# A change to a kernel

A Trainium2 kernel in raw Bass. Each change is traced through the code before it is run; then its result is given, and at the end why.

## The inputs

From the reference program:

~~~python
kernel_name = 'mk_gnn_resnorm_d1_gnn_r8_71a1ea'
~~~

The reference program's inputs, by name, type and shape:

~~~text
x: float32 [12500, 16]
src: int32 [400000]
dst: int32 [400000]
edge_attr_13: float32 [400000, 13]
L0_gnn_fnet_w1: float32 [13, 32]
L0_gnn_fnet_b1: float32 [32]
L0_gnn_fnet_w2: float32 [32, 256]
L0_gnn_fnet_b2: float32 [256]
L0_gnn_gru_w_ih: float32 [48, 16]
L0_gnn_gru_w_hh: float32 [48, 16]
L0_gnn_gru_b_ih: float32 [48]
L0_gnn_gru_b_hh: float32 [48]
~~~

## The kernel

This version passes the check below. Parts that the changes do not touch are left out, as marked.

~~~python
from contextlib import ExitStack
import concourse.bass as bass
from concourse import mybir
P = 128
BANK = 512
F32 = mybir.dt.float32
I32 = mybir.dt.int32
U32 = mybir.dt.uint32
ALU = mybir.AluOpType
ACT = mybir.ActivationFunctionType
AX_X = mybir.AxisListType.X
WIN = 10
SPAN = 144
XWIN = 64
TPB = 16
BPS = 4
TPS = TPB * BPS
HT = BPS * 2
HPS = TPS // HT
TSETS = 2
TQ = TPB // TSETS
STEPS_OF = HPS // TSETS
BPR = 2
QUADS = 4
QS = 32
CNT = 32
ONES = 32
SPLIT = 4
AHEAD = 2 * BPS
CHUNK = 12
# ... lines 31 to 37 stand in the diff
PARTS = 2
LOW_BITS = 12
AR = 25
KB = 4
I16 = mybir.dt.int16
F32R = mybir.dt.float32r
def pe_tiles(rnd, k):
    first, some = sum(BY_PE[rnd][:k]), BY_PE[rnd][k]
    return [(first + j, sum(GT[:k + 1]) - some + j, HT * (k + 1) - some + j) for j in range(some)]
def gnn_program(nc, x, x_t, src_tiles, src_pe_rows, src_pe_cols, dst_rows, dst_tiles, ef_t, w1_diag, w2_io, w2_oi,
                ih_t, hh_t, gate_b, b2, out):
    N, C = x.shape
    NSUP = dst_rows.shape[0]
# ... lines 51 to 55 left out
    CA = C + 1
# ... lines 57 to 59 left out
    TPR = TPB * BPR
    NT = NSUP * TPS
    PAIRS = NSUP // 2
    GROUP = TQ * WIN
    Q = N // QUADS
    KP = N // (KB * AR)
    RP = 125
    RJ = Q // RP
    ROUNDS = 2
    JW = BANK // P
    STEPS = [(RP * j, RP * min(JW, RJ - j), j, min(JW, RJ - j)) for j in range(0, RJ, JW)]
    GW = RP * JW
    NS = len(STEPS)
    assert KP * KB * AR == N and KP <= P
    assert NSUP % 2 == 1 and NSUP <= P and N % QUADS == 0 and Q % RP == 0 and C == 16
    assert (NSUP - 1) * TPS < EDGE_TILES <= NT and HA == 33
    def is_real(s, at):
        return not isinstance(s, int) or s * TPS + (at % BPS) * TPB + at // BPS < EDGE_TILES
# ... lines 78 to 80 left out
    def pool_places(rnd, s, k):
        made = 0 if isinstance(s, int) and s == 0 else BY_PE[rnd][k]
        return [at for at in range(k * HT, (k + 1) * HT - made) if is_real(s, at)]
    def landed(rnd, i, par, k):
        buf, _ = ring(rnd, i, par)
        earlier = sum(len(pool_places(r, s, k)) for r in range(rnd) for s in range(NSUP)
                      if ring(r, s // 2, s % 2)[0] == buf)
        usual = HT - BY_PE[rnd][k]
        first = len(pool_places(rnd, 0, k)) - usual if par == 0 else 0
        last = len(pool_places(rnd, NSUP - 1, k)) - usual if isinstance(i, int) and i == PAIRS else 0
        return i * (16 * usual) + 16 * (earlier + usual + first + last)
    def keys_use(rnd, i, par):
        buf, use = ring(rnd, i, par)
        return use - sum(ring(r, 0, 0)[0] == buf for r in range(rnd + 1))
    def pe_total(rnd):
# ... lines 96 to 103 stand in the diff
    low_d = nc.dram_tensor("low_d", [NR, BPR], F32, kind="Internal").ap()
    key_d = nc.dram_tensor("key_d", [NSUP, TG * P], I16, kind="Internal").ap()
    h_d = nc.dram_tensor("h_d", [NSUP, P, TPS * HA], F32, kind="Internal").ap()
    deg_d = nc.dram_tensor("deg_d", [N], F32, kind="Internal").ap()
    shift_d = nc.dram_tensor("shift_d", [TQ, NR, 2 * BPR], F32, kind="Internal").ap()
    with ExitStack() as ctx:
# ... lines 110 to 119 left out
        mask = sb("mask", [GROUP, TQ])
# ... lines 121 to 126 left out
        iota = sb("iota", [P, SPAN])
        lane = sb("lane", [GROUP, 1])
# ... lines 129 to 135 left out
        perm = sb("perm", [NR, TQ, 2 * BPR])
# ... lines 137 to 141 left out
        xg = sb("xg", [P, 2, TPS, CA])
        rel = sb("rel", [P, NT])
        fan = sb("fan", [P, 2, HT, C, WIN])
        shared = sb("shared", [P, 8 * GW + QUADS * RJ * C])
        pev = shared[:, 0:C * TPB * WIN].rearrange("p (i t n) -> p i t n", i=C, n=WIN)
        hot_sb = shared[:, 3000:3000 + TSETS * BPS * GROUP].rearrange("p (j b t n) -> p j b t n", j=TSETS, b=BPS, n=WIN)
        own = shared[0:GROUP, 3640:3640 + 2 * CA * TQ]
        near_tmp, far_tmp = (shared[:, lo:lo + CHUNK * TPB] for lo in (3920, 4120))
        picked = shared[:, 4320:4320 + 3 * C * AR].rearrange("p (m c a) -> p m c a", m=3, a=AR)
        agg_sb = sb("agg_sb", [P, TPB * WIN])
        agg_t = sb("agg_t", [GROUP, 2, 2 * BPS, CNT + 1])
        slot_of = sb("slot_of", [GROUP, NSUP * 2 * BPS])
        place = sb("place", [GROUP, 2 * BPS, SPAN])
# ... lines 155 to 166 left out
        parts = sb("parts", [P, PARTS, KB, AR * C], F32R)
        src_hot = sb("src_hot", [P, 2, KB, max(GT) * P], F32R)
        neg_key = sb("neg_key", [P, KB])
        at_hot = sb("at_hot", [P, TG, AR])
# ... lines 171 to 188 left out
        stages = (acc_all[0:KP, TPR * P:], h_flat[0:KP, :])
        nodes_f = [t[:, 0:KB * AR * C] for t in stages]
        upper_f = [t[:, KB * AR * C:KB * AR * C + BANK] for t in stages]
        nodes_part = [parts[0:KP, m].rearrange("p k w -> p (k w)") for m in range(PARTS)]
# ... lines 193 to 198 left out
        rows = spare[0:RP, 8 * GW:8 * GW + QUADS * RJ * C].rearrange(
            "p (q j c) -> p q j c", q=QUADS, j=RJ)
        cent = fan[:].rearrange("p k a b c -> p (k a b c)")[0:RP, 0:QUADS * RJ * C].rearrange(
            "p (q j c) -> p q j c", q=QUADS, j=RJ)
# ... lines 203 to 211 stand in the diff
        hot = ps_all[:, 7 * BANK + SPAN:7 * BANK + SPAN + 2 * HT * WIN].rearrange(
            "p (k t n) -> p k t n", k=2, n=WIN)
# ... lines 214 to 220 stand in the diff
        s_dst = sem("s_dst")
        s_dst_nat = sem("s_dst_nat")
        s_base = sem("s_base")
        s_base_d = sem("s_base_d")
# ... lines 225 to 239 left out
        s_xg = [[sem(f"s_xg{m}_{k}") for k in range(HPS)] for m in range(2)]
# ... lines 241 to 246 left out
        s_at_hot = sem("s_at_hot")
        s_src_far = sem("s_src_far")
        s_src_hot = sem("s_src_hot")
        s_g = sem("s_g")
        s_picked = sem("s_picked")
        s_xg_pe = sem("s_xg_pe")
# ... lines 253 to 258 left out
        s_own = sem("s_own")
        s_own_cut = sem("s_own_cut")
        s_sums = sem("s_sums")
# ... lines 262 to 266 left out
        s_agg = sem("s_agg")
        s_agg_sb = sem("s_agg_sb")
        s_turn = sem("s_turn")
        s_agg_t = sem("s_agg_t")
        s_place = sem("s_place")
        s_sc = sem("s_sc")
        s_add = sem("s_add")
        s_super = sem("s_super")
# ... lines 275 to 307 left out
        def node_rows(table, c):
            off, w, _, jn = STEPS[c]
            return table.rearrange("(q n) c -> q n c", q=QUADS)[:, off:off + w, :].rearrange(
                "q (p j) c -> p q (j c)", j=jn)
        def step_rows(t, c):
            _, _, j, jn = STEPS[c]
            return t[:, :, j:j + jn, :]
        def step_bank(c):
            jn = STEPS[c][3]
            lo = TR_BANK0 + (c % 2) * BANK
# ... lines 318 to 320 left out
        def for_supers(eng, emit, many=1):
# ... lines 322 to 330 left out
        def is_first(i, par):
            return isinstance(i, int) and i == 0 and par == 0
        def is_last(i):
            return isinstance(i, int) and i == PAIRS
        def wait_pos(eng, s, value):
            if not (isinstance(value, int) and value <= 0):
                eng.wait_ge(s, value)
        @block.sync
        def _(sp):
            for rnd in range(ROUNDS):
                def emit(i, par, rnd=rnd):
                    sup = 2 * i + par
                    done = rnd * NSUP + sup - 1
                    buf, _ = ring(rnd, i, par)
                    wait_pos(sp, s_super, done)
# ... lines 346 to 352 left out
                    if is_first(i, par) and rnd == 0:
                        sp.dma_start(src_row.bitcast(I32), src_pe_rows).then_inc(s_src, 16)
                        sp.dma_start(src_col.bitcast(I32), src_pe_cols).then_inc(s_src, 16)
                        sp.dma_start(nodes_f[0],
                                     x.rearrange("(p n) c -> p (n c)", p=KP)).then_inc(s_node, 16)
# ... lines 358 to 360 left out
                    if not is_last(i):
                        wait_pos(sp, s_src_hot, pe_total(rnd) if is_first(i, par) else pe_count(rnd, sup, 0))
                        sp.dma_start(keys[:, 1 - buf, :],
                                     key_d[bass.ds(sup + 1, 1), :].to_broadcast([P, TG * P])).then_inc(
# ... lines 365 to 378 left out
                    if is_first(i, par) and rnd > 0:
                        sp.wait_ge(s_g, pe_total(rnd))
                        sp.wait_ge(s_table, 16 * NS * rnd)
                        sp.dma_start(nodes_f[1],
                                     table2.rearrange("(p n) c -> p (n c)", p=KP)).then_inc(s_node, 16)
                for_supers(sp, emit)
                if rnd == 0:
                    for q in range(QUADS):
                        lo = QS * q + C
                        sp.dma_start(mh[lo:lo + C, 0:Q], x_t[:, q * Q:(q + 1) * Q]).then_inc(s_mh, 16)
                    sp.wait_ge(s_relu, NSUP * HPS)
                    last_buf, _ = ring(0, PAIRS, 0)
                    sp.dma_start(h_d[NSUP - 1], h_sb[:, last_buf].rearrange("p t k -> p (t k)")).then_inc(s_h_out[last_buf], 16)
                    sp.wait_ge(s_end, 1)
                    sp.dma_start(deg_d.unsqueeze(0), acc[CNT:CNT + 1, 0:N]).then_inc(s_deg_d, 16)
                    sp.wait_ge(s_deg_d, 16)
                    for q in range(QUADS):
# ... lines 396 to 398 left out
                        sp.dma_start(deg[q * 8 + NS - 1:q * 8 + NS, 0:Q - whole],
                                     deg_d[q * Q + whole:(q + 1) * Q].unsqueeze(0)).then_inc(s_deg, 16)
            sp.wait_ge(s_super, ROUNDS * NSUP - 1)
# ... lines 402 to 410 left out
        def _(pool):
# ... lines 412 to 421 left out
            for rnd in range(ROUNDS):
# ... lines 423 to 425 left out
                def emit(i, par, rnd=rnd, rows_of=rows_of):
# ... lines 427 to 429 left out
                    wait_pos(pool, s_super, rnd * NSUP + sup - 1)
# ... lines 431 to 441 left out
                if rnd == ROUNDS - 1:
                    pool.wait_ge(s_rstd, 1)
                    pool.tensor_tensor(rows[:, :, SPLIT * JW:], cent[:, :, SPLIT * JW:],
                                       stat[:, 0, :, SPLIT * JW:].unsqueeze(3).to_broadcast(
                                           [RP, QUADS, RJ - SPLIT * JW, C]), ALU.mult).then_inc(s_y_pool, 1)
                if rnd < ROUNDS - 1:
# ... lines 448 to 451 left out
                    pool.memset(acc[:, N:N + SPAN], 0.0).then_inc(s_zero, 1)
        @block.scalar
        def _(act):
# ... lines 455 to 462 left out
            for t in range(1, TQ):
                act.dma_start(lane[t * WIN:(t + 1) * WIN, :], lane[0:WIN, :]).then_inc(s_lane, 16)
# ... lines 465 to 470 left out
            act.dma_start(base_b, base_d.rearrange("r t -> (r t)").unsqueeze(0)
                          .to_broadcast([P, NT])).then_inc(s_base_b, 16)
            act.dma_start(low_b, low_d.rearrange("r t -> (r t)").unsqueeze(0)
                          .to_broadcast([P, NBLK])).then_inc(s_base_b, 16)
# ... lines 475 to 478 left out
            act.dma_start(meta[0:1, 0:2 * NBLK], meta_d.rearrange("k n -> (k n)").unsqueeze(0)).then_inc(s_meta, 16)
            for t in range(TQ):
                act.dma_start(slot_of[t * WIN:(t + 1) * WIN, :],
                              shift_d[t].rearrange("r g -> (r g)").unsqueeze(0)
                              .to_broadcast([WIN, NSUP * 2 * BPS])).then_inc(s_slot, 16)
            act.wait_ge(s_fill, FILLED_GRU)
            for q in range(QUADS):
                lo = QS * q
# ... lines 487 to 495 left out
            def keep_products(sup, k):
                act.wait_ge(s_p, sup * HPS + k + 1)
                act.copy(pev[:, :, 2 * k:2 * k + 2, :].rearrange("p i u n -> p u i n"),
                         ps_p[k % 2][:, 0:2 * C * WIN].rearrange("p (u i n) -> p u i n", u=2, i=C)).then_inc(s_pev, 1)
            def keep_agg(sup):
                act.wait_ge(s_agg, sup + 1)
                act.copy(agg_sb[:], ps_agg[:, 0:TPB * WIN]).then_inc(s_agg_sb, 1)
            def keep_turned(sup, buf):
                act.wait_ge(s_turn, sup + 1)
                act.copy(agg_t[:, buf].rearrange("p (b j) c -> p j b c", j=TSETS)[:, :, :, 0:C],
                         ps_agg[0:GROUP, 0:TSETS * BPS * C].rearrange("p (j b c) -> p j b c", j=TSETS, c=C)).then_inc(
                             s_agg_t, 1)
            def src_hots(rnd, i, par, s, k):
                buf, use = ring(rnd, i, par)
                first, some = sum(GT[:k + 1]) - BY_PE[rnd][k], BY_PE[rnd][k]
                if k == 0:
                    act.wait_ge(s_keys[buf], 16 * keys_use(rnd, i, par))
                if k > 1:
                    act.wait_ge(s_g, pe_count(rnd, s, sum(BY_PE[rnd][:k - 1])))
                else:
                    wait_pos(act, s_g, pe_count(rnd, s, 0) - (1 - k) * (0 if isinstance(s, int) and s == 1 else BY_PE[rnd][HPS - 1]))
                for kb in range(KB):
                    act.activation(src_hot[:, k % 2, kb, 0:some * P], keys[:, buf, first * P:(first + some) * P],
                                   ACT.Abs, bias=neg_key[:, kb:kb + 1]).then_inc(s_src_far, 1)
                act.wait_ge(s_src_far, KB * (HPS * (rnd * (NSUP - 1) + s - 1) + k + 1))
                hot_of = src_hot[:, k % 2, :, 0:some * P]
                act.activation(hot_of, hot_of.bitcast(F32), ACT.Relu, bias=1.0, scale=-1.0).then_inc(s_src_hot, some)
            def pack(rnd, c):
                off, w, _, _ = STEPS[c]
                act.wait_ge(s_mixed, rnd * NS + c + 1)
                for q in range(QUADS):
                    last = act.copy(mh[QS * q:QS * q + C, off:off + w], ps_mix[QS * q:QS * q + C, 0:w])
                last.then_inc(s_pack, 1)
# ... lines 529 to 541 left out
            act.copy(acc_all[0:CNT + 1, :], iota[0:CNT + 1, 0:1].to_broadcast([CNT + 1, N + SPAN])).then_inc(s_acc, 1)
            act.wait_ge(s_key_d, 16)
            act.wait_ge(s_iota, 3)
            for rnd in range(ROUNDS):
                def emit(i, par, rnd=rnd):
                    sup = rnd * NSUP + 2 * i + par
                    buf, _ = ring(rnd, i, par)
                    for k in range(HPS):
                        if k == 0 and not is_last(i):
# ... lines 551 to 565 stand in the diff
                keep_turned(rnd * NSUP + NSUP - 1, last_buf)
                act.wait_ge(s_gru, 16 * GRU_LOADS)
                act.activation(warm[:], bias[:, 0:1], ACT.Sigmoid)
                act.wait_ge(s_end, rnd + 1)
                pack(rnd, 0)
                pack(rnd, 1)
                for c, (off, w, _, _) in enumerate(STEPS):
# ... lines 573 to 576 left out
                    act.activation(r_q[:, c % 2, 0:w], ps_all[:, R_BANK:R_BANK + w], ACT.Sigmoid,
                                   bias=bias_rz[:, 0:1])
                    act.activation(z_q[:, c % 2, 0:w], ps_all[:, Z_BANK:Z_BANK + w], ACT.Sigmoid,
# ... lines 580 to 597 left out
        def _(pe):
            pe.wait_ge(s_net, 16 * NET_LOADS)
            def hidden(rnd, i, par, sup, k):
                buf, use = ring(rnd, i, par)
                if k == 0:
                    pe.wait_ge(s_ef[buf], 16 * use)
# ... lines 604 to 617 stand in the diff
                pe.wait_ge(s_fan, sup * HPS + k + 1)
                wait_pos(pe, s_pev, sup * HPS + k - 1)
                for u in range(2):
                    for b in range(BPS):
                        last = pe.matmul(
                            ps_p[k % 2][b * HID:(b + 1) * HID, u * C * WIN:(u + 1) * C * WIN],
# ... lines 624 to 649 stand in the diff
                                     pev[:, i].rearrange("p t n -> p (t n)"), start=(i < 2), stop=(i >= C - 2))
# ... lines 651 to 668 stand in the diff
                                         place[:, 2 * b + j, :], start=(j == 0), stop=(j == 1))
                last.then_inc(s_sc, 1)
            for k in range(HPS):
                hidden(0, 0, 0, 0, k)
# ... lines 673 to 678 left out
            for rnd in range(ROUNDS):
                if rnd > 0:
                    pe.wait_ge(s_rows, NS * rnd)
                def emit(i, par, rnd=rnd):
                    s = 2 * i + par
                    sup = rnd * NSUP + s
                    buf, _ = ring(rnd, i, par)
                    if rnd == 0:
                        pe.wait_ge(s_relu, (sup + 1) * HPS)
# ... lines 688 to 712 stand in the diff
                        with pe.Fori(0, BPS) as b:
                            n_x = pe.value_load(meta[0:1, bass.ds(s * BPS + b + NBLK, 1)],
                                                min_val=0, max_val=N // XWIN + 1)
                            with pe.If(n_x > 0):
                                with pe.Fori(0, TPB):
# ... lines 718 to 724 left out
                                    with pe.Fori(0, n_x):
                                        pe.reg_add(sums_x, sums_x, 1)
                                        pe.wait_ge(s_hot_x, sums_x)
                                        pe.matmul(ps_x[0:CNT + 1, P + WC:P + WC + XWIN], msg_x[:], hot_x[:],
# ... lines 729 to 739 stand in the diff
                pe.wait_ge(s_gru, 16 * GRU_LOADS)
                pe.wait_ge(s_relu, NSUP * HPS)
                pe.wait_ge(s_agg_t, (rnd + 1) * NSUP)
                def transposes(c):
                    off, w, _, jn = STEPS[c]
# ... lines 745 to 747 left out
                    for j in range(jn):
                        col = TR_BANK0 + (c % 2) * BANK + j * P
                        nodes = mh[:, off:off + w].rearrange("c (p j) -> c j p", j=jn)[:, j, :]
                        last = pe.matmul(ps_all[0:RP, col:col + P], nodes,
                                         (ident if rnd < ROUNDS - 1 else center)[:], start=True, stop=True)
                    last.then_inc(s_tr, 1)
# ... lines 754 to 758 left out
                def combine(c):
                    off, w, _, _ = STEPS[c]
                    if c == 0:
                        pe.wait_ge(s_mix, 1)
                        pe.wait_ge(s_add, (rnd + 1) * NSUP * BPS)
                    else:
                        pe.wait_ge(s_pack, rnd * NS + c)
                    for q in range(QUADS):
                        last = pe.matmul(ps_mix[QS * q:QS * q + C, 0:w], mix[:], acc[0:2 * C, q * Q + off:q * Q + off + w],
                                         start=True, stop=True)
                    last.then_inc(s_mixed, 1)
# ... lines 770 to 772 left out
                for c, (off, w, _, _) in enumerate(STEPS):
# ... lines 774 to 779 left out
                    def gate(g, lo, both=mh[:, off:off + w], w=w):
                        return pe.matmul(ps_all[:, lo:lo + w], gate_w[:, g, :], both, start=True, stop=True)
# ... lines 782 to 795 left out
        def _(dve):
# ... lines 797 to 813 left out
            dve.tensor_reduce(lo_hi[:, 0, :], by_tile, AX_X, ALU.min).then_inc(s_tab, 1)
            dve.tensor_reduce(lo_hi[:, 1, :], by_tile, AX_X, ALU.max).then_inc(s_tab, 1)
# ... lines 816 to 818 left out
            dve.tensor_reduce(low[:], by_block(lo_hi[:, 0, :]), AX_X, ALU.min).then_inc(s_tab, 1)
# ... lines 820 to 846 left out
            dve.tensor_reduce(meta_w[:, 1, :], by_block(far_i), AX_X, ALU.max).then_inc(s_tab, 1)
# ... lines 848 to 873 left out
            def relative(lo, hi):
# ... lines 875 to 885 left out
                link(dve.tensor_tensor(cut(rel).rearrange("p (s t b) -> p s b t", t=TPB, b=BPS),
                                       near_of.rearrange("p (s b t) -> p s b t", t=TPB, b=BPS),
                                       more.rearrange("p (s b t) -> p s b t", t=TPB, b=BPS), ALU.add))
            relative(0, AHEAD)
            dve.wait_ge(s_meta, 16)
            dve.tensor_reduce(meta[0:1, 2 * NBLK:2 * NBLK + NSUP],
                              meta[0:1, NBLK:2 * NBLK].rearrange("a (s b) -> a s b", b=BPS), AX_X,
                              ALU.max).then_inc(s_more, 1)
            dve.wait_ge(s_more, 1)
            dve.wait_ge(s_slot, 16 * TQ)
            dve.wait_ge(s_lane, 16 * (TQ - 1))
            link(dve.tensor_scalar(slot_of[:], slot_of[:], lane[:, 0:1], None, ALU.add))
# ... lines 898 to 900 left out
            dve.tensor_reduce(mask[:], ident[0:GROUP, 0:GROUP].rearrange("p (t n) -> p t n", n=WIN), AX_X, ALU.add)
            dve.tensor_tensor(fold[:], ident[:, 0:BPS * C], ident[:, BPS * C:2 * BPS * C], ALU.add)
# ... lines 903 to 908 left out
            near = iota_ps[:, 0:WIN].unsqueeze(1).to_broadcast([P, HT, WIN])
            def one_hot(rnd, s, k):
                wait_pos(dve, s_hot_sb, (rnd * NSUP + s) * HPS + (k - 1))
                dve.tensor_tensor(hot[:, k % 2], near,
                                  rel[:, bass.ds(s * TPS + k * HT, HT)].unsqueeze(2).to_broadcast([P, HT, WIN]),
                                  ALU.is_equal).then_inc(s_hot, 1)
            def spread(rnd, i, par, sup, k):
                buf, _ = ring(rnd, i, par)
# ... lines 917 to 919 left out
                if not is_first(i, par):
                    dve.wait_ge(s_xg_pe, pe_count(rnd, 2 * i + par, sum(BY_PE[rnd][:k + 1])))
                dve.tensor_tensor(fan[:, k % 2],
                                  xg[:, buf, k * HT:(k + 1) * HT, 0:C].unsqueeze(3).to_broadcast([P, HT, C, WIN]),
                                  hot[:, k % 2].unsqueeze(2).to_broadcast([P, HT, C, WIN]),
                                  ALU.mult).then_inc(s_fan, 1)
            def keep_hot(k):
# ... lines 927 to 968 stand in the diff
                                  slot_of[:, bass.ds(s * 2 * BPS, 2 * BPS)].unsqueeze(2).to_broadcast(
                                      [GROUP, 2 * BPS, SPAN]),
                                  ALU.is_equal).then_inc(s_place, 1)
            def add_windows(rnd, s, sup, pair):
                rows_out = CNT + 1 if rnd == 0 else 2 * C
                for b in (2 * pair, 2 * pair + 1):
                    start = dve.value_load(meta[0:1, bass.ds(s * BPS + b, 1)], min_val=0, max_val=N)
                    if b % 2 == 0:
                        dve.wait_ge(s_sc, 2 * sup + pair + 1)
                    wait_pos(dve, s_add, sup * BPS + b)
                    window = acc[0:rows_out, bass.ds(start, SPAN)]
                    dve.tensor_tensor(window, window, ps_window(b)[0:rows_out, :], ALU.add).then_inc(s_add, 1)
            for rnd in range(ROUNDS):
# ... lines 982 to 985 left out
                def emit(i, par, rnd=rnd):
                    s = 2 * i + par
                    sup = rnd * NSUP + s
                    buf, _ = ring(rnd, i, par)
                    for k in range(HPS):
                        spread(rnd, i, par, sup, k)
                        if k + 1 < HPS:
                            one_hot(rnd, s, k + 1)
                        elif not is_last(i):
# ... lines 995 to 1019 stand in the diff
                                relative(lo, min(NBLK, lo + CHUNK))
# ... lines 1021 to 1030 stand in the diff
                                          min_val=0, max_val=N // XWIN + 1)
                    with dve.If(more > 0):
                        if rnd == 0:
                            dve.wait_ge(s_relu, (sup + 1) * HPS)
                        else:
# ... lines 1036 to 1038 left out
                        with dve.Fori(0, BPS) as b:
                            n_x = dve.value_load(meta[0:1, bass.ds(s * BPS + b + NBLK, 1)],
                                                 min_val=0, max_val=N // XWIN + 1)
                            with dve.If(n_x > 0):
                                start = dve.value_load(meta[0:1, bass.ds(s * BPS + b, 1)],
                                                       min_val=0, max_val=N)
                                with dve.Fori(0, TPB) as t:
# ... lines 1046 to 1048 left out
                                    dve.tensor_copy(x_x[:], xg[:, buf, bass.ds(t * BPS + b, 1), 0:C].rearrange(
# ... lines 1050 to 1056 left out
                                    dve.tensor_tensor(
                                        prod_x[:], ps_x[:, P:P + WC].rearrange("p (o i) -> p o i", o=C),
                                        x_x[:].unsqueeze(1).to_broadcast([P, C, C]), ALU.mult)
                                    dve.drain()
                                    dve.tensor_reduce(msg_x[:, 0:C], prod_x[:], AX_X, ALU.add)
                                    dve.drain()
                                    dve.reg_mov(start_x, start)
                                    with dve.Fori(0, n_x):
                                        dve.tensor_scalar(rel_x[:], rel_x[:], -float(XWIN), None, ALU.add)
                                        dve.drain()
                                        dve.tensor_tensor(hot_x[:], iota[:, 0:XWIN],
                                                          rel_x[:].to_broadcast([P, XWIN]), ALU.is_equal)
# ... lines 1069 to 1072 left out
                                        window = acc[:, bass.ds(at_x, XWIN)]
                                        dve.tensor_tensor(window, window,
                                                          ps_x[0:CNT + 1, P + WC:P + WC + XWIN], ALU.add)
                                        dve.drain()
                                        dve.reg_add(start_x, start_x, XWIN)
                    dve.drain().then_inc(s_super, 1)
# ... lines 1079 to 1082 left out
                if rnd == ROUNDS - 1:
                    dve.wait_ge(s_xrows, 16 * NS)
                    link(dve.tensor_reduce(stat[:, 0], xrows, AX_X, ALU.add))
                    link(dve.tensor_scalar(stat[:, 0], stat[:, 0], 1.0 / C, None, ALU.mult))
# ... lines 1087 to 1094 stand in the diff
                rows_out = CNT + 1 if rnd == 0 else 2 * C
                for b in range(BPS):
                    if b % 2 == 0:
# ... lines 1098 to 1104 stand in the diff
                    off, w, _, _ = STEPS[c]
                    both = mh[:, off:off + w]
                    dve.wait_ge(s_pack, rnd * NS + c + 1)
                    dve.wait_ge(s_share, rnd * NS + c + 1)
                    dve.tensor_tensor(both, both, ps_inv[:, 0:w], ALU.mult).then_inc(s_norm, 1)
                def before_n(c):
# ... lines 1111 to 1114 left out
                    link(dve.scalar_tensor_tensor(out=t, in0=ps_all[:, HN_BANK:HN_BANK + w],
                                                  scalar=bias[:, 5:6], in1=r, op0=ALU.add, op1=ALU.mult))
                    dve.tensor_tensor(t, t, ps_all[:, IN_BANK:IN_BANK + w], ALU.add).then_inc(s_pre, 1)
                def new_h(c):
                    off, w, _, _ = STEPS[c]
# ... lines 1120 to 1122 left out
                    link(dve.tensor_tensor(t, t, z, ALU.mult))
                    dve.tensor_tensor(h, n, t, ALU.add).then_inc(s_new, 1)
                def residual(c):
                    dve.wait_ge(s_tr, rnd * NS + c + 1)
                    dve.tensor_tensor(step_rows(cent, c), step_bank(c), step_rows(xrows, c), ALU.add).then_inc(s_rows, 1)
                def deviation(c):
                    _, _, j, jn = STEPS[c]
                    dve.wait_ge(s_sq, c + 1)
                    dve.tensor_reduce(stat[:, 0, :, j:j + jn], step_rows(rows, c), AX_X, ALU.add).then_inc(s_var, 1)
                if rnd == 0:
# ... lines 1133 to 1135 left out
                    link(dve.tensor_tensor(bias_rz[:], bias[:, 0:2], bias[:, 3:5], ALU.add))
                    for q in range(QUADS):
                        lo = QS * q
                        dve.tensor_copy(share[:, :, lo:lo + C],
                                        ident[0:ONES + 1, q * 8:q * 8 + NS].unsqueeze(2).to_broadcast([ONES + 1, NS, C]))
                        dve.tensor_copy(share[:, :, lo + C:lo + 2 * C],
                                        ident[0:ONES + 1, ONES:ONES + 1].unsqueeze(2).to_broadcast([ONES + 1, NS, C]))
                    by_quad = ident[:].rearrange("p (q t c) -> p q t c", q=QUADS, c=C)
                    link(dve.tensor_reduce(center[:, 0:QUADS], by_quad[:, :, 1, :], AX_X, ALU.add))
                    link(dve.tensor_scalar(spread_of[:], center[:, 0:QUADS], -1.0 / C, None, ALU.mult))
# ... lines 1146 to 1171 left out
            dve.tensor_tensor(rows[:, :, 0:SPLIT * JW], cent[:, :, 0:SPLIT * JW],
                              stat[:, 0, :, 0:SPLIT * JW].unsqueeze(3).to_broadcast([RP, QUADS, SPLIT * JW, C]),
                              ALU.mult).then_inc(s_y, 1)
def kernel(x, src, dst, edge_attr_13, L0_gnn_fnet_w1, L0_gnn_fnet_b1, L0_gnn_fnet_w2, L0_gnn_fnet_b2,
# ... lines 1176 to 1181 left out
    N, C = x.shape
# ... lines 1183 to 1186 left out
    NSUP = -(-E // SE)
# ... lines 1188 to 1227 left out
~~~

## The check

Each version is built for the chip and then run in the instruction-level simulator with its race detector on. The run must end, and the outputs must be finite and agree with the reference within bounds. A version can fail by a data race, a semaphore race, a deadlock, NaN or inf, wrong values, a read of memory that it has not written, or a refusal by the build. The simulator fills memory that was never written with NaN and refuses most reads of bytes that still belong to an earlier tile.

## Change 1, to the kernel above

~~~diff
--- before.py
+++ after.py
@@ -31,7 +31,7 @@
 LN_EPS = 1e-5
 BY_PE = ((3, 3, 3, 3, 3, 2, 3, 2), (3, 3, 3, 3, 3, 3, 3, 2))
 LEAD = 3
-LATE, EARLY = 0, 2
+OWN_OF = ((0, (0,)), (0, (1,)), (0, (2, 3)), (1, (0, 1)), (1, (2, 3)))
 PE_PAIRS = 7
 GT = [max(r[k] for r in BY_PE) for k in range(HPS)]
 TG = sum(GT)
@@ -96,8 +96,9 @@
         return (NSUP - 1) * sum(sum(BY_PE[r]) for r in range(rnd))
     def pe_count(rnd, s, n):
         return pe_total(rnd) + (s - 1) * sum(BY_PE[rnd]) + n
-    def pe_slot(rnd, par, n):
-        return ((par + 1) * sum(BY_PE[rnd]) + n) % 2
+    def slot_free(rnd, k, j):
+        back = 1 if BY_PE[rnd][k - 1] > j else 2
+        return sum(BY_PE[rnd][:k - back]) + j if k >= back else sum(BY_PE[rnd][:k - back]) - sum(BY_PE[rnd]) + j
     table2 = nc.dram_tensor("h_rows", [N, C], F32, kind="Internal").ap()
     meta_d = nc.dram_tensor("meta_d", [2, NBLK], I32, kind="Internal").ap()
     base_d = nc.dram_tensor("base_d", [NR, TPR], F32, kind="Internal").ap()
@@ -203,9 +204,10 @@
         ps_all = ps("ps_all", [P, 8 * BANK])
         ps_p = [ps_all[:, b * BANK:(b + 1) * BANK] for b in (0, 1)]
         ps_h = ps_all[:, 2 * BANK:3 * BANK]
-        ps_g = [ps_all[:, b * BANK:b * BANK + AR * C] for b in (3, 6)]
+        ps_g = [ps_all[:, b * BANK:b * BANK + AR * C] for b in (3, 6, 5)]
         ps_agg = ps_all[:, 4 * BANK:5 * BANK]
-        ps_own = [ps_agg[0:GROUP, TPB * WIN + u * CA * TQ:TPB * WIN + (u + 1) * CA * TQ] for u in range(2)]
+        ps_own = [ps_agg[0:GROUP, lo:lo + len(blocks) * CA * TQ].rearrange("g (u w) -> g u w", u=len(blocks))
+                  for _, blocks in OWN_OF for lo in (TPB * WIN if len(blocks) == 2 else 2 * SPAN,)]
         ps_mix = ps_all[:, 7 * BANK:8 * BANK]
         ps_x = ps_all[:, 4 * BANK:5 * BANK]
         iota_ps = ps_all[:, 7 * BANK:7 * BANK + SPAN]
@@ -214,7 +216,7 @@
         R_BANK, Z_BANK, IN_BANK, HN_BANK, TR_BANK0 = (BANK * b for b in range(5))
         ps_inv = ps_all[:, 6 * BANK:7 * BANK]
         I_N, R, Z, H_N = range(4)
-        def ps_window(b, bank=5):
+        def ps_window(b, bank=4):
             return ps_all[:, bank * BANK + (b % 2) * SPAN:bank * BANK + (b % 2 + 1) * SPAN]
         s_net = sem("s_net")
         s_gru = sem("s_gru")
@@ -551,15 +553,17 @@
                             src_hots(rnd, i + par, 1 - par, 2 * i + par + 1, 0)
                         if k == 0 and not is_first(i, par):
                             keep_agg(sup - 1)
-                        if k == 4 and not is_first(i, par):
+                        if k > 0 and k + 1 < HPS and not is_last(i):
+                            src_hots(rnd, i + par, 1 - par, 2 * i + par + 1, k + 1)
+                        keep_products(sup, k)
+                        if k == 2 and not is_first(i, par):
                             keep_turned(sup - 1, 1 - buf)
-                        keep_products(sup, k)
                         if rnd == 0 and not is_last(i):
                             if k == 0:
                                 wait_pos(act, s_h_out[1 - buf], 16 * (i + par))
                             relu(sup + 1, 1 - buf, k)
-                        if not is_last(i) and k + 1 < HPS:
-                            src_hots(rnd, i + par, 1 - par, 2 * i + par + 1, k + 1)
+                        if not is_last(i) and k == 0:
+                            src_hots(rnd, i + par, 1 - par, 2 * i + par + 1, 1)
                 for_supers(act, emit)
                 last_buf, _ = ring(rnd, PAIRS, 0)
                 keep_agg(rnd * NSUP + NSUP - 1)
@@ -604,14 +608,16 @@
                 wait_pos(pe, s_relu, sup * HPS + k)
                 pe.matmul(ps_h[:, 0:HT * HA], ef[:, buf, k, :], w1_sb[:],
                           start=True, stop=True).then_inc(s_h, 1)
-            def gather_rows(rnd, par, s, k):
+            def gather_rows(rnd, s, k):
                 for j, (n, _, _) in enumerate(pe_tiles(rnd, k)):
-                    count, slot = pe_count(rnd, s, n), pe_slot(rnd, par, n)
-                    pe.wait_ge(s_src_hot, count + 1)
-                    wait_pos(pe, s_picked, count - 1)
+                    pe.wait_ge(s_src_hot, pe_count(rnd, s, n) + 1)
+                    if isinstance(s, int) and s == 1 and slot_free(rnd, k, j) < 0:
+                        wait_pos(pe, s_picked, pe_total(rnd))
+                    else:
+                        pe.wait_ge(s_picked, pe_count(rnd, s, slot_free(rnd, k, j)) + 1)
                     for kb in range(KB):
                         for m in range(PARTS):
-                            last = pe.matmul(ps_g[slot], src_hot[0:KP, k % 2, kb, j * P:(j + 1) * P], parts[0:KP, m, kb, :],
+                            last = pe.matmul(ps_g[j], src_hot[0:KP, k % 2, kb, j * P:(j + 1) * P], parts[0:KP, m, kb, :],
                                              start=(kb == 0 and m == 0), stop=(kb == KB - 1 and m == PARTS - 1))
                     last.then_inc(s_g, 1)
             def products(sup, buf, k):
@@ -624,26 +630,20 @@
                             h_sb[:, buf, k * HT + u * BPS + b, 0:HID],
                             fan[:, k % 2, u * BPS + b].rearrange("p i n -> p (i n)"), start=True, stop=True)
                 last.then_inc(s_p, 1)
-            def own_sums(rnd, sup, buf, j, pair, at_end=False):
+            def own_sums(rnd, sup, buf, n):
+                j, blocks = OWN_OF[n]
                 ca = CA if rnd == 0 else C
                 pe.wait_ge(s_hot_sb, sup * HPS + (j + 1) * STEPS_OF)
-                wait_pos(pe, s_own_cut, 4 * sup + 2 * j + pair)
-                if pair == 0:
-                    if j == 0:
-                        wait_pos(pe, s_agg_t, sup)
-                    elif at_end:
-                        pe.wait_ge(s_super, sup + 1)
-                    else:
-                        pe.wait_ge(s_agg_sb, sup + 1)
-                for u in range(2):
-                    b = 2 * pair + u
-                    last = pe.matmul(ps_own[u][:, 0:TQ * ca], hot_sb[:, j, b].rearrange("p t n -> p (t n)"),
+                wait_pos(pe, s_own_cut, len(OWN_OF) * sup + n)
+                for u, b in enumerate(blocks):
+                    last = pe.matmul(ps_own[n][:, u, 0:TQ * ca], hot_sb[:, j, b].rearrange("p t n -> p (t n)"),
                                      xg[:, buf].rearrange("p (j t b) c -> p j b t c", j=TSETS, b=BPS)[:, j, b, :, 0:ca],
                                      start=True, stop=True)
                 last.then_inc(s_own, 1)
             def aggregate(sup):
                 pe.wait_ge(s_pev, (sup + 1) * HPS)
                 pe.wait_ge(s_super, sup + 1)
+                pe.wait_ge(s_own_cut, len(OWN_OF) * sup + 3)
                 for i in range(C):
                     lo = (i % 2) * BPS * C
                     last = pe.matmul(ps_agg[lo:lo + BPS * C, 0:TPB * WIN], w2s[:, i, :],
@@ -651,18 +651,18 @@
                 last.then_inc(s_agg, 1)
             def turn(sup):
                 pe.wait_ge(s_agg_sb, sup + 1)
-                pe.wait_ge(s_own_cut, 4 * (sup + 1))
+                pe.wait_ge(s_own_cut, len(OWN_OF) * sup + 4)
                 for j in range(TSETS):
                     last = pe.matmul(ps_agg[0:GROUP, j * BPS * C:(j + 1) * BPS * C],
                                      agg_sb[:, j * GROUP:(j + 1) * GROUP], fold[:], start=True, stop=True)
                 last.then_inc(s_turn, 1)
-            def scatter(rnd, sup, buf, pair, bank=5):
+            def scatter(rnd, sup, buf, pair, bank=4):
                 rows_out = CNT + 1 if rnd == 0 else 2 * C
                 if pair == 0:
                     pe.wait_ge(s_agg_t, sup + 1)
-                    pe.wait_ge(s_sums, 4 * (sup + 1))
+                    pe.wait_ge(s_sums, len(OWN_OF) * (sup + 1))
                     pe.wait_ge(s_place, sup + 1)
-                wait_pos(pe, s_add, sup * BPS + (2 * pair if bank == 5 else 0))
+                wait_pos(pe, s_add, sup * BPS + (2 * pair if bank == 4 else 0))
                 for b in (2 * pair, 2 * pair + 1):
                     for j in range(2):
                         last = pe.matmul(ps_window(b, bank)[0:rows_out, :], agg_t[:, buf, 2 * b + j, 0:rows_out],
@@ -688,25 +688,28 @@
                     else:
                         pe.wait_ge(s_h_in[buf], 16 * (i + 1))
                     for k in range(HPS):
-                        if k == 0 and not is_first(i, par):
-                            aggregate(sup - 1)
-                        if k == 7 and not is_first(i, par):
-                            scatter(rnd, sup - 1, 1 - buf, 1)
                         products(sup, buf, k)
-                        if k == 5 and not is_first(i, par):
-                            scatter(rnd, sup - 1, 1 - buf, 0)
+                        if rnd == 0 and not is_last(i):
+                            hidden(rnd, i + par, 1 - par, sup + 1, k)
+                        if not is_first(i, par):
+                            if k == 0:
+                                aggregate(sup - 1)
+                                own_sums(rnd, sup - 1, 1 - buf, 3)
+                            if k == 2:
+                                turn(sup - 1)
+                                own_sums(rnd, sup - 1, 1 - buf, 4)
+                            if k in (4, 5):
+                                scatter(rnd, sup - 1, 1 - buf, k - 4)
+                        if k in (4, 5):
+                            own_sums(rnd, sup, buf, k - 4)
+                        if k == 6:
+                            if not is_first(i, par):
+                                pe.wait_ge(s_add, sup * BPS)
+                            own_sums(rnd, sup, buf, 2)
                         if not is_last(i):
-                            if rnd == 0:
-                                hidden(rnd, i + par, 1 - par, sup + 1, k)
                             if is_first(i, par) and k == 0:
                                 pe.wait_ge(s_parts, rnd + 1)
-                            gather_rows(rnd, 1 - par, s + 1, k)
-                        if k in (1, 2) and not is_first(i, par):
-                            own_sums(rnd, sup - 1, 1 - buf, 1, k - 1)
-                        if k == 3 and not is_first(i, par):
-                            turn(sup - 1)
-                        if k in (STEPS_OF + 1, STEPS_OF + 2):
-                            own_sums(rnd, sup, buf, 0, k - STEPS_OF - 1)
+                            gather_rows(rnd, s + 1, k)
                     more = pe.value_load(meta[0:1, bass.ds(s + 2 * NBLK, 1)],
                                          min_val=0, max_val=N // XWIN + 1)
                     with pe.If(more > 0):
@@ -729,11 +732,11 @@
                                                   start=True, stop=True).then_inc(s_sum_x, 1)
                 for_supers(pe, emit, PE_PAIRS)
                 last_sup, (last_buf, _) = rnd * NSUP + NSUP - 1, ring(rnd, PAIRS, 0)
-                own_sums(rnd, last_sup, last_buf, 1, 0, at_end=True)
-                own_sums(rnd, last_sup, last_buf, 1, 1, at_end=True)
-                pe.wait_ge(s_own_cut, 4 * (last_sup + 1))
                 aggregate(last_sup)
+                own_sums(rnd, last_sup, last_buf, 3)
                 turn(last_sup)
+                own_sums(rnd, last_sup, last_buf, 4)
+                pe.wait_ge(s_own_cut, len(OWN_OF) * (last_sup + 1))
                 scatter(rnd, last_sup, last_buf, 0)
                 pe.wait_ge(s_picked, pe_total(rnd + 1))
                 scatter(rnd, last_sup, last_buf, 1, bank=6)
@@ -927,42 +930,38 @@
                 at = 2 * (k % STEPS_OF)
                 dve.tensor_copy(hot_sb[:, k // STEPS_OF, :, at:at + 2, :].rearrange("p b u n -> p u b n"),
                                 hot[:, k % 2].rearrange("p (u b) n -> p u b n", u=2)).then_inc(s_hot_sb, 1)
-            def keep_own(rnd, sup, buf, j, pair):
-                ca, n = CA if rnd == 0 else C, 4 * sup + 2 * j + pair
-                dve.wait_ge(s_own, n + 1)
-                wait_pos(dve, s_sums, n)
-                both = ps_agg[0:GROUP, TPB * WIN:TPB * WIN + 2 * CA * TQ].rearrange("g (u w) -> g u w", u=2)
-                mine = own[:, 0:2 * ca * TQ].rearrange("g (u c t) -> g u c t", u=2, t=TQ)
-                dve.tensor_tensor(mine, both[:, :, 0:TQ * ca].rearrange("g u (t c) -> g u c t", c=ca),
-                                  mask[:].unsqueeze(1).unsqueeze(1).to_broadcast([GROUP, 2, ca, TQ]),
+            def keep_own(rnd, sup, buf, n):
+                j, blocks = OWN_OF[n]
+                ca, count, many = CA if rnd == 0 else C, len(OWN_OF) * sup + n, len(blocks)
+                dve.wait_ge(s_own, count + 1)
+                wait_pos(dve, s_sums, count)
+                mine = own[:, 0:many * ca * TQ].rearrange("g (u c t) -> g u c t", u=many, t=TQ)
+                dve.tensor_tensor(mine, ps_own[n][:, :, 0:TQ * ca].rearrange("g u (t c) -> g u c t", c=ca),
+                                  mask[:].unsqueeze(1).unsqueeze(1).to_broadcast([GROUP, many, ca, TQ]),
                                   ALU.mult).then_inc(s_own_cut, 1)
-                dve.wait_ge(s_own_cut, n + 1)
-                dve.tensor_reduce(agg_t[:, buf].rearrange("g (b j) c -> g j b c", j=TSETS)[:, j, 2 * pair:2 * pair + 2, C:C + ca],
+                dve.wait_ge(s_own_cut, count + 1)
+                dve.tensor_reduce(agg_t[:, buf].rearrange("g (b j) c -> g j b c", j=TSETS)[:, j, blocks[0]:blocks[-1] + 1, C:C + ca],
                                   mine, AX_X, ALU.add).then_inc(s_sums, 1)
             def rows_hot(rnd, s):
                 wait_pos(dve, s_picked, pe_count(rnd, s, 0))
                 dve.tensor_tensor(at_hot[:], iota_ps[:, 0:AR].unsqueeze(1).to_broadcast([P, TG, AR]),
                                   at_pe[:, bass.ds(s * TG, TG)].unsqueeze(2).to_broadcast([P, TG, AR]),
                                   ALU.is_equal).then_inc(s_at_hot, 1)
-            def early(rnd, k):
-                return pe_tiles(rnd, k)[:-2]
-            def late(rnd, k):
-                return pe_tiles(rnd, k)[-2:]
-            def pick_rows(rnd, par, s, tiles, place):
-                for j, (n, u, _) in enumerate(tiles):
-                    if n == 0:
-                        dve.wait_ge(s_at_hot, rnd * (NSUP - 1) + s)
-                    dve.wait_ge(s_g, pe_count(rnd, s, n) + 1)
-                    wait_pos(dve, s_xg_pe, pe_count(rnd, s, n - j))
-                    dve.tensor_tensor(picked[:, place + j], ps_g[pe_slot(rnd, par, n)].rearrange("p (a c) -> p c a", a=AR),
-                                      at_hot[:, u].unsqueeze(1).to_broadcast([P, C, AR]),
-                                      ALU.mult).then_inc(s_picked, 1)
-            def keep_rows(rnd, par, s, buf, tiles, place):
-                if tiles:
-                    (n, _, at), many = tiles[0], len(tiles)
-                    dve.wait_ge(s_picked, pe_count(rnd, s, n) + many)
-                    dve.tensor_reduce(xg[:, buf, at:at + many, 0:C], picked[:, place:place + many], AX_X,
-                                      ALU.add).then_inc(s_xg_pe, many)
+            def pick_rows(rnd, s, k, js):
+                for j, (n, u, _) in enumerate(pe_tiles(rnd, k)):
+                    if j in js:
+                        if n == 0:
+                            dve.wait_ge(s_at_hot, rnd * (NSUP - 1) + s)
+                        dve.wait_ge(s_g, pe_count(rnd, s, n) + 1)
+                        wait_pos(dve, s_xg_pe, pe_count(rnd, s, n - j))
+                        dve.tensor_tensor(picked[:, j], ps_g[j].rearrange("p (a c) -> p c a", a=AR),
+                                          at_hot[:, u].unsqueeze(1).to_broadcast([P, C, AR]),
+                                          ALU.mult).then_inc(s_picked, 1)
+            def keep_rows(rnd, s, buf, k):
+                (n, _, at), many = pe_tiles(rnd, k)[0], BY_PE[rnd][k]
+                dve.wait_ge(s_picked, pe_count(rnd, s, n) + many)
+                dve.tensor_reduce(xg[:, buf, at:at + many, 0:C], picked[:, 0:many], AX_X,
+                                  ALU.add).then_inc(s_xg_pe, many)
             def places(s, sup):
                 wait_pos(dve, s_sc, 2 * sup)
                 dve.tensor_tensor(place[:], iota_ps[0:GROUP].unsqueeze(1).to_broadcast([GROUP, 2 * BPS, SPAN]),
@@ -995,25 +994,28 @@
                             one_hot(rnd, s + 1, 0)
                         if k > 0:
                             if not is_last(i):
-                                keep_rows(rnd, 1 - par, s + 1, 1 - buf, early(rnd, k - 1), EARLY)
-                                pick_rows(rnd, 1 - par, s + 1, late(rnd, k - 1), LATE)
+                                pick_rows(rnd, s + 1, k - 1, (0, 1))
                         elif not is_first(i, par):
-                            keep_rows(rnd, par, s, buf, early(rnd, HPS - 1), EARLY)
-                            pick_rows(rnd, par, s, late(rnd, HPS - 1), LATE)
+                            pick_rows(rnd, s, HPS - 1, (0, 1))
+                        keep_hot(k)
+                        if not is_first(i, par):
+                            if k in (1, 3):
+                                keep_own(rnd, sup - 1, 1 - buf, 3 + k // 2)
+                            if k in (5, 6):
+                                add_windows(rnd, s - 1, sup - 1, k - 5)
+                        if k in (5, 6, 7):
+                            keep_own(rnd, sup, buf, k - 5)
+                        if k > 0:
+                            if not is_last(i):
+                                pick_rows(rnd, s + 1, k - 1, (2,))
+                                keep_rows(rnd, s + 1, 1 - buf, k - 1)
+                        elif not is_first(i, par):
+                            pick_rows(rnd, s, HPS - 1, (2,))
+                            keep_rows(rnd, s, buf, HPS - 1)
                         if not is_last(i) and k == 0:
                             rows_hot(rnd, s + 1)
                         if is_first(i, par) and k == 0 and rnd > 0:
                             split_nodes(rnd)
-                        keep_hot(k)
-                        if k > 0:
-                            if not is_last(i):
-                                keep_rows(rnd, 1 - par, s + 1, 1 - buf, late(rnd, k - 1), LATE)
-                        elif not is_first(i, par):
-                            keep_rows(rnd, par, s, buf, late(rnd, HPS - 1), LATE)
-                        if k in (2, 3) and not is_first(i, par):
-                            keep_own(rnd, sup - 1, 1 - buf, 1, k - 2)
-                        if k in (STEPS_OF + 2, STEPS_OF + 3):
-                            keep_own(rnd, sup, buf, 0, k - STEPS_OF - 2)
                         if rnd == 0 and isinstance(i, int) and i == 0:
                             lo = AHEAD + (par * HPS + k) * CHUNK
                             if lo < NBLK:
@@ -1021,10 +1023,6 @@
                         if not is_first(i, par):
                             if k == 2:
                                 places(s - 1, sup - 1)
-                            if k >= 6:
-                                add_windows(rnd, s - 1, sup - 1, k - 6)
-                        if not is_last(i):
-                            pick_rows(rnd, 1 - par, s + 1, early(rnd, k), EARLY)
                     if is_first(i, par) and rnd == 0:
                         dve.wait_ge(s_acc, 1)
                     more = dve.value_load(meta[0:1, bass.ds(s + 2 * NBLK, 1)],
@@ -1087,8 +1085,8 @@
                     dve.tensor_tensor(xrows, xrows, stat[:, 0].unsqueeze(3).to_broadcast([RP, QUADS, RJ, C]),
                                       ALU.subtract)
                 last, (last_buf, _) = rnd * NSUP + NSUP - 1, ring(rnd, PAIRS, 0)
-                keep_own(rnd, last, last_buf, 1, 0)
-                keep_own(rnd, last, last_buf, 1, 1)
+                keep_own(rnd, last, last_buf, 3)
+                keep_own(rnd, last, last_buf, 4)
                 places(NSUP - 1, last)
                 starts = [dve.value_load(meta[0:1, (NSUP - 1) * BPS + b:(NSUP - 1) * BPS + b + 1], min_val=0,
                                          max_val=N) for b in range(BPS)]
@@ -1098,7 +1096,7 @@
                         dve.wait_ge(s_sc, 2 * last + b // 2 + 1)
                     wait_pos(dve, s_add, last * BPS + b)
                     window = acc[0:rows_out, bass.ds(starts[b], SPAN)]
-                    dve.tensor_tensor(window, window, ps_window(b, 5 if b < 2 else 6)[0:rows_out, :],
+                    dve.tensor_tensor(window, window, ps_window(b, 4 if b < 2 else 6)[0:rows_out, :],
                                       ALU.add).then_inc(s_add, 1)
                 dve.drain().then_inc(s_end, 1)
                 def mean(c):
~~~

### Trace

1. Hunks in order.
- `OWN_OF` replaces `LATE, EARLY`: five own-sum groups per super.
- `slot_free` replaces `pe_slot`.
- `ps_g` takes banks 3, 6, 5. `ps_own[0]` and `[1]` are bank 4 columns 288:424; `[2]` to `[4]` are columns 160:432.
- `ps_window` default bank 5 becomes 4: columns 0:144 and 144:288.
- ScalarE: for k > 0 `src_hots(k+1)` moves ahead of `keep_products`; `keep_turned` moves to k=2.
- `gather_rows` writes `ps_g[j]`, with a new `s_picked` wait.
- `own_sums` loses its waits on `s_agg_t`, `s_super`, `s_agg_sb`.
- `aggregate` gains `s_own_cut >= 5*sup+3`; `turn` waits `5*sup+4`; `scatter` waits `s_sums >= 5*(sup+1)`.
- The TensorE loop and tail are reordered.
- VectorE: `keep_own`, `pick_rows`, `keep_rows`, loop and tail are rewritten; the tail reads bank 4.

2. Bank 4 now holds every phase. The Trainium skill, page "PSUM — Partial Sum Buffer", states that two engines on one bank and quadrant collide even at disjoint columns and even read against read. TensorE order in super `sup`, with p = sup-1: aggregate(p), own3(p) at k=0; turn(p), own4(p) at k=2; scatter0(p), own0(sup) at k=4; scatter1(p), own1(sup) at k=5; own2(sup) at k=6. Each is tested below with sup=1, p=0.

3. Does own3(0) collide with `keep_agg`? TensorE issues aggregate(0), which increments `s_agg` to 1, then own3(0) with waits `s_hot_sb >= 8` and `s_own_cut >= 3`, both already met. ScalarE waits `s_agg >= 1` and copies `ps_agg[:, 0:160]` on all 128 partitions. Own3 writes columns 160:432 on partitions 0:80 of that bank. The removed `pe.wait_ge(s_agg_sb, sup + 1)` ordered exactly this pair. Nothing printed makes `keep_agg` wait on `s_own`: `s_agg` fires on aggregate's last matmul, before own3's two matmuls finish. A TensorE write and a ScalarE read of bank 4, quadrants 0 to 2, are unordered. The bytes are disjoint; the bank is shared.

4. The reverse pairing. `keep_own(0, 3)` at VectorE k=1 waits `s_own >= 4` and `s_sums >= 3`, then reads columns 160:432. `keep_agg` may still be reading 0:160, since VectorE has no wait on `s_agg_sb`. An indirect chain is tested: `spread(k=1)` precedes it; its printed wait is `s_xg_pe`, and lines 917 to 919 are left out. The following `pick_rows(s+1, 0, (0,1))` waits `s_g` for gather_rows(s+1,0), which needs `src_hots(…,0)`, issued on ScalarE before `keep_agg`. No printed line orders the two reads.

5. How far do same-bank pairs differ from the passing code? There own(1,0) waited `s_agg_sb`, so ScalarE had finished; turn waited for all cuts; own(0,0) waited `s_agg_t`. Every bank 4 pair of two engines was serialised there, and the change drops that serialisation for own3.

6. Turn and own4. Turn(0) waits `s_agg_sb >= 1` and `s_own_cut >= 4`, and writes columns 0:128 (2 × BPS·C = 128). Own4(0) follows with `s_own_cut >= 4`, already met, writing 160:432. `keep_turned` waits `s_turn >= 1` and reads 0:128, partitions 0:80. The collision pattern of step 3 repeats: ScalarE read against TensorE write in one bank.

7. Scatter0(0) waits `s_agg_t >= 1`, `s_sums >= 5`, `s_place >= 1`, `s_add >= 0`. It writes 0:288, over turn's and own4's bytes; `s_agg_t >= 1` follows `keep_turned` and `s_sums >= 5` follows cut 4, so these byte overlaps close. Own0(1) waits `s_own_cut >= 5` and writes 288:424. `add_windows(pair 0)` waits `s_sc >= 1`, which does not cover own0, and reads 0:288; in super 1 `pick_rows(s+1, 4, (0,1))` has already waited `s_g` for a matmul issued after own0, but the last super has no such `pick_rows`, so there own0 may be writing: VectorE read against TensorE write, same bank, disjoint columns.

8. Scatter1(0) waits `s_add >= 2` and rewrites 0:288. VectorE at k=5 runs add_windows pair 0, then `keep_own(1, 0)` reading 288:424. Scatter1 is released by `s_add` just as that read starts: another same-bank pair. Own1(1) waits `s_own_cut >= 6`, closing the bytes 288:424. Own2(1) waits `s_add >= 4` and `s_own_cut >= 7` before writing 160:432, which closes its byte overlaps. Aggregate(1) waits `s_super >= 2` and `s_own_cut >= 8`, after cut 2 of super 1.

9. Accumulation bits. Own matmuls use start and stop each; they clear bits only, and each is issued after the previous group's last matmul. The same page states that matmuls complete in program order, so no partial sum is lost.

10. Gather slots, round 0, prefix sums 0, 3, 6, 9, 12, 15, 17, 20, total 22. k=1, j=0: back 1, value 0, waits pick count base+1. k=0, j=0: `BY_PE[-1]`=2>0, sum of `[:-1]`=20, minus 22 = -2: tile 20 of the previous super, slot 0. k=0, j=2: back 2, 17-22+2 = -3: tile 19, slot 2 of k=6. k=6, j=2: back 2, 12+2 = 14, slot 2 of k=4. k=1, j=2 gives 2. All name the last reader of that bank. For s=1 negatives wait `pe_total(rnd)`. Bank 5 no longer carries windows in the loop.

11. Deadlock on the gather chain? `src_hots(k+1)` waits `s_g` for groups up to k-1, issued by TensorE in step k-1, before products(k); for k > 0 `keep_products(k)` follows it. `src_hot[(k+1)%2]` was read by group k-1, covered. VectorE at k=5: add_windows needs scatter0 (TensorE k=4); scatter0 needs `places` (k=2), `keep_own` 4 (k=3), `keep_turned` (ScalarE k=2). Own0(1) needs `s_hot_sb >= 12`, from keep_hot(3). TensorE k=6 waits `s_add >= 4`, from VectorE k=6, which needs scatter1 of k=5. Gather(k) waits picks of group k-1, done at VectorE step k, whose keep_own calls need only TensorE step k-1. No cycle forms.

12. `picked[:, j]` is rewritten after `s_xg_pe >= count(n-j)`, the previous group's reduce. `spread(k)` of super s needs groups up to k; group 7 is kept at k=0. `rows_hot(s+1)` waits all picks of s, now issued before it on VectorE. `agg_t[:, buf]` columns C onward for super 1 go to the other buffer than scatter(0) reads; two supers later, own0 follows long after the earlier scatter through `s_own`. `own` holds 272 values for two blocks, which fits.

13. Tail. Aggregate, own3, turn, own4 repeat the pairs of steps 3 and 6. `s_own_cut >= 5*(last+1)` precedes scatter0 into bank 4; scatter1 goes to bank 6 after `s_picked`, with `s_add >= last*4`. Byte order holds there.

14. Weighing. Counts, slots and byte overlaps close, and no deadlock appears. Bank 4 is now touched by two engines with no ordering in several places; the first met is own3(0) against `keep_agg(0)` at k=0 of the second super, caused by the removed `s_agg_sb` wait, and it is unordered on every schedule. The columns are disjoint, so a detector working on bytes alone would pass the version; the layout at 288 and 160 keeps bytes apart throughout. A PSUM bank conflict is the expected first failure, with a pass as the next most likely outcome.

Verdict before the run: it fails with a data race (chance of passing: 42 in 100).

### Result

The version failed with a data race.

~~~text
PsumBankConflict: PSUM bank conflict (core 0): Activation READ(ps_all) and the earlier PE WRITE(ps_all) both use PSUM bank 4, partitions 0-31, and nothing orders them: the earlier instruction is PE instruction #287 and engine Activation is only synchronized with PE instructions through #285.
Prior Instruction I-3642 :  PE Matmult out=[dt.float32@ps_all_set+2344:[[4096, 80], [1, 136]]] in=[dt.float32@xg_set+561:[[2176, 128], [68, 8], [1, 17]], dt.float32@shared_set+3400:[[5600, 128], [1, 80]]] start_tensor_calc=True stop_tensor_calc=True tile_size=(128, 128) tile_position=(0, 0)  update:S[s_own]++1
Current Instruction I-2083 : ACT TensorCopy wait:S[s_agg]>=1 out=[dt.float32@agg_sb_set:[[160, 128], [1, 160]]] in=[dt.float32@ps_all_set+2048:[[4096, 128], [1, 160]]]  update:S[s_agg_sb]++1
~~~

## Trying a fix

Step 3 found it: PE #287, own3's second matmul (+2344, bank 4 column 296), is unordered with `keep_agg`'s read at +2048, whose `s_agg` wait reaches #285. A repair needs every bank 4 write gated by the preceding reads; steps 4, 6, 7 and 8 name the other pairs.

~~~diff
--- before.py
+++ after.py
@@ -636,4 +636,8 @@
                 pe.wait_ge(s_hot_sb, sup * HPS + (j + 1) * STEPS_OF)
                 wait_pos(pe, s_own_cut, len(OWN_OF) * sup + n)
+                if n == 3:
+                    pe.wait_ge(s_agg_sb, sup + 1)
+                if n == 4:
+                    pe.wait_ge(s_agg_t, sup + 1)
                 for u, b in enumerate(blocks):
                     last = pe.matmul(ps_own[n][:, u, 0:TQ * ca], hot_sb[:, j, b].rearrange("p t n -> p (t n)"),
@@ -1002,8 +1006,8 @@
                             if k in (1, 3):
                                 keep_own(rnd, sup - 1, 1 - buf, 3 + k // 2)
-                            if k in (5, 6):
-                                add_windows(rnd, s - 1, sup - 1, k - 5)
                         if k in (5, 6, 7):
                             keep_own(rnd, sup, buf, k - 5)
+                        if k in (5, 6) and not is_first(i, par):
+                            add_windows(rnd, s - 1, sup - 1, k - 5)
                         if k > 0:
                             if not is_last(i):
~~~

The two waits order own3 and own4 after ScalarE's reads, and thereby the VectorE reads too. With `keep_own` ahead of `add_windows`, both reads follow own0 or own1, and scatter1's `s_add` wait covers both. Neither wait forms a cycle: `keep_agg` and `keep_turned` need only earlier TensorE work. The main risk is a left-out Pool wait, likely guarding `xg`, that relied on `turn` following all own sums. The bank order now closes, so a pass is likelier. Chance of passing: 77 in 100.

The patched version passed the check.

The pass fits the added order in steps 3, 4, 6, 7, 8 and 13; the Pool wait was a guess at left-out lines, and the patched version was not run on a chip. It cures the fault, giving up group 3 beside `keep_agg` and group 4 beside `keep_turned`. "name the other pairs" omits two: `keep_turned` against `keep_own` 4, and group 1's matmul against the window read of pair 1 at k=6. "covers both" holds for scatter1 at k=5; at k=6 own2's waits serve. No hunk was tested alone.

## Why change 1 failed

The rule comes from the Trainium skill, "PSUM — Partial Sum Buffer": two engines on one bank and quadrant must be ordered, even at disjoint columns. Before the change, `pe.wait_ge(s_agg_sb, sup + 1)` held group 3's matmuls back until the copy had finished.

By that page, an overlap on a chip raises `PSUM_COLLISION` and mostly gives the reader wrong data (not run).

The trace in hindsight. One clause of step 14 is false as written: the layout alone does not keep bytes apart throughout, since columns 160:432 overlap the windows at 0:288 and the groups at 288:424, and the waits traced in steps 7 and 8 close those overlaps. Step 3 decided it.

The result settles step 14's guess about a detector working on bytes alone: the check goes by bank and partitions. Step 4 rested on left-out lines in `spread`; step 5's "Every bank 4 pair" did not trace `ps_x`, whose lines are partly left out.

The message does not report the other pairs, and the patched version orders each. Step 4: group 3 waits on `s_agg_sb`, so `s_own` releases VectorE only after the copy. Step 6: group 4 waits on `s_agg_t`, which puts `keep_own` behind `keep_turned` too. Steps 7 and 8: `keep_own` now precedes `add_windows`, so the window read follows group 0 or 1, and the next TensorE write waits on `s_add`. Step 13: the tail calls the same `own_sums` and gets the same two waits.

To carry over. When a change reorders matmuls that share a PSUM bank, find which matmul raises the semaphore that releases each ScalarE or VectorE read, and check that every matmul issued after it into the same bank and quadrant is ordered against that read: behind it, by its own wait or by that of an earlier matmul, or ahead of it, by a wait of the reading engine before the read that covers this matmul. Order the accesses of ScalarE and VectorE to that bank and quadrant against each other too, reads against reads included. Disjoint columns do not close the pair.
